# A change to a kernel

A Trainium2 kernel in Tile for eight cores. Each change is traced through the code before it is run; then its result is given, and at the end why.

## The inputs

From the reference program:

~~~python
kernel_name = 'mk_adaln_d2_jaxref_r8_3ee3b4'
~~~

The reference program's inputs, by name, type and shape, before any split over the cores:

~~~text
L0_attn_x: bfloat16 [1, 2048, 256]
L0_attn_Wq: bfloat16 [256, 256]
L0_attn_bq: bfloat16 [256]
L0_attn_Wk: bfloat16 [256, 256]
L0_attn_bk: bfloat16 [256]
L0_attn_Wv: bfloat16 [256, 256]
L0_attn_bv: bfloat16 [256]
L0_ffn_router_w: bfloat16 [8, 256]
L0_ffn_gate_w: bfloat16 [8, 256, 176]
L0_ffn_up_w: bfloat16 [8, 256, 176]
L0_ffn_down_w: bfloat16 [8, 176, 256]
L0_ffn_s_gate_w: bfloat16 [256, 352]
L0_ffn_s_gate_b: bfloat16 [352]
L0_ffn_s_up_w: bfloat16 [256, 352]
L0_ffn_s_up_b: bfloat16 [352]
L0_ffn_s_down_w: bfloat16 [352, 256]
L0_ffn_s_down_b: bfloat16 [256]
L0_c: bfloat16 [1, 256]
L0_wmod: bfloat16 [256, 1536]
L1_attn_A_l: bfloat16 [32, 32]
L1_attn_r_l: bfloat16 [1]
L1_attn_B_l: bfloat16 [32, 32]
L1_attn_C_l: bfloat16 [32, 32]
L1_ffn_weight: bfloat16 [256, 256]
L1_ffn_bias: bfloat16 [256]
L1_c: bfloat16 [1, 256]
L1_wmod: bfloat16 [256, 1536]
~~~

## The kernel

This version passes the check below. Parts that the changes do not touch are left out, as marked.

~~~python
import numpy as np
import concourse.bass as bass
import concourse.tile as tile
from concourse import mybir
F32 = mybir.dt.float32
BF = mybir.dt.bfloat16
ALU = mybir.AluOpType
ACT = mybir.ActivationFunctionType
AX = mybir.AxisListType
ET = mybir.EngineType
LIMIT = float((4 * 64) ** 2)
P = 128
CORES = [list(range(8))]
def input_shard_spec():
    return {"L0_attn_x": (None, ("core_a", "core_b", "hbm"), None)}
class K:
    def __init__(self, tc, ins, outs):
        self.tc, self.nc, self.ins, self.out = tc, tc.nc, ins, outs[0]
    def early_loads(self):
        nc, ins, w = self.nc, self.ins, self.w
        warm = w.tile([P, 1], F32, name="warm")
        nc.vector.memset(warm[:], 0.0)
        self.xt = w.tile([P, 2, 256], BF, name="xt")
        nc.sync.dma_start(out=self.xt[:], in_=ins["L0_attn_x"][0].rearrange("(s p) f -> p s f", p=P))
        self.wmod = [w.tile([P, 2, 1536], BF, name=f"wmod{l}") for l in range(2)]
        self.wm = [ins[f"L{l}_wmod"].rearrange("(k p) f -> p k f", p=P) for l in range(2)]
        self.c = [w.tile([P, 2], BF, name=f"c{l}") for l in range(2)]
# ... lines 28 to 30 left out
        def wload(name, key):
            t = w.tile([P, 2, 256], BF, name=name)
            nc.sync.dma_start(out=t[:], in_=ins[key].rearrange("(k p) f -> p k f", p=P))
            return t
        def col(key):
            t = w.tile([P, 2], BF, name=key + "_c")
            nc.sync.dma_start(out=t[:], in_=ins[key].rearrange("(k p) -> p k", p=P))
            return t
# ... lines 39 to 42 left out
        self.mhalf = w.tile([P, 2], F32, name="mhalf")
        nc.gpsimd.memset(self.mhalf[:], -0.5)
        self.ones = w.tile([P, P], BF, name="ones")
        nc.gpsimd.memset(self.ones[:], 1.0)
        self.idb = w.tile([P, P], BF, name="idb")
        nc.gpsimd.affine_select(out=self.idb[:], in_=self.ones[:], pattern=[[1, P]], compare_op=ALU.is_equal, fill=0.0, base=0, channel_multiplier=-1)
        junk = self.op.tile([P, 512], F32, tag="O", name="junk")
        for _ in range(34):
            nc.tensor.matmul(out=junk[:, 0:128], lhsT=self.ones[:], rhs=self.ones[:], start=True, stop=True)
        d = w.tile([P, 2, 4], BF, name="m4d")
        nc.gpsimd.affine_select(out=d[:], in_=self.ones[:, 0:8].rearrange("p (a i) -> p a i", a=2), pattern=[[-64, 2], [-16, 4]], compare_op=ALU.is_ge, fill=0.0, base=0, channel_multiplier=1)
        e = w.tile([P, 2, 4], BF, name="m4e")
        nc.gpsimd.affine_select(out=e[:], in_=d[:], pattern=[[64, 2], [16, 4]], compare_op=ALU.is_ge, fill=0.0, base=15, channel_multiplier=-1)
        m4 = w.tile([P, 4], BF, name="m4s")
        nc.gpsimd.tensor_tensor(out=m4[:], in0=e[:, 0, :], in1=e[:, 1, :], op=ALU.add)
        self.m4 = w.tile([P, 4, P], BF, name="m4")
        nc.vector.tensor_copy(out=self.m4[:], in_=m4[:].unsqueeze(2).to_broadcast([P, 4, P]))
        self.vk = w.tile([P, 2, 273], BF, name="vk")
        nc.gpsimd.memset(self.vk[:], 1.0)
        self.vmine = self.vk[:, :, 0:272].rearrange("p t (h d) -> p t h d", h=16)
        hd = w.tile([P, 8], BF, name="hd0")
        nc.gpsimd.affine_select(out=hd[:], in_=self.ones[:, 0:8], pattern=[[-16, 8]], compare_op=ALU.is_ge, fill=0.0, base=0, channel_multiplier=1)
        self.heads = w.tile([P, 8], BF, name="heads")
        nc.gpsimd.affine_select(out=self.heads[:], in_=hd[:], pattern=[[16, 8]], compare_op=ALU.is_ge, fill=0.0, base=15, channel_multiplier=-1)
        self.bkb, self.bqb = bk, bq
    def mid_loads(self):
        nc, ins, w = self.nc, self.ins, self.w
        nc.sync.dma_start(out=self.wmod[0][:, :, 512:1536], in_=self.wm[0][:, :, 512:1536])
        self.bv_r = self.row("L0_attn_bv")
        nc.sync.dma_start(out=self.c[1][:], in_=ins["L1_c"][0].rearrange("(k p) -> p k", p=P))
        self.rw = w.tile([8, 256], BF, name="rw")
        nc.sync.dma_start(out=self.rw[:], in_=ins["L0_ffn_router_w"][:, :])
    def row(self, key, n=256):
        t = self.w.tile([P, n], BF, name=key + "_r")
        self.nc.sync.dma_start(out=t[:], in_=self.ins[key].rearrange("(o f) -> o f", o=1).to_broadcast([P, n]))
        return t
    def late_loads(self):
        nc, ins, w = self.nc, self.ins, self.w
# ... lines 81 to 83 left out
        self.abc = w.tile([32, 3, 32], BF, name="abc")
# ... lines 85 to 87 left out
        self.fw = w.tile([P, 2, 256], BF, name="fw")
# ... lines 89 to 95 left out
        self.sel = w.tile([8, 11, P], BF, name="sel")
# ... lines 97 to 100 left out
        self.flag = w.tile([P, 1], F32, name="flag")
# ... lines 102 to 106 left out
        gw = ins["L0_ffn_gate_w"].rearrange("e (k p) i -> p k e i", p=P)
        uw = ins["L0_ffn_up_w"].rearrange("e (k p) i -> p k e i", p=P)
# ... lines 109 to 111 left out
    def dw_load(self):
        nc, ins = self.nc, self.ins
        nc.sync.dma_start(out=self.dw[:, 0:11, :], in_=ins["L0_ffn_down_w"].rearrange("e i f -> (e i) f").rearrange("(c p) f -> p c f", p=P))
        sd = ins["L0_ffn_s_down_w"]
        nc.sync.dma_start(out=self.dw[:, 11:13, :], in_=sd[0:256, :].rearrange("(c p) f -> p c f", p=P))
        nc.sync.dma_start(out=self.dw[0:96, 13, :], in_=sd[256:352, :])
    def pads(self):
        nc, w = self.nc, self.w
        self.gw = w.tile([P, 2, 1792], BF, name="gw")
        self.uw = w.tile([P, 2, 1792], BF, name="uw")
        self.dw = w.tile([P, 14, 256], BF, name="dw")
        self.sb = w.tile([P, 2, 384], BF, name="sbias")
# ... lines 124 to 127 left out
        self.idf = w.tile([P, P], F32, name="idf")
        nc.gpsimd.tensor_copy(out=self.idf[:], in_=self.idb[:])
        self.cb = [w.tile([P, 14, P], BF, name=f"cb{T}") for T in range(2)]
        for T in range(2):
            nc.gpsimd.memset(self.cb[T][:, 11:14, :], 0.5)
    def mod_prep(self, l):
        nc, w = self.nc, self.w
        c = self.c[l]
        th = w.tile([P, 2], F32, name=f"mt{l}")
        nc.scalar.activation(out=th[:], in_=c[:], func=ACT.Tanh, scale=0.5)
        nc.gpsimd.tensor_scalar(out=th[:], in0=th[:], scalar1=1.0, scalar2=0.5, op0=ALU.add, op1=ALU.mult)
        s = w.tile([P, 2], F32, name=f"ms{l}")
        nc.gpsimd.tensor_tensor(out=s[:], in0=th[:], in1=c[:], op=ALU.mult)
        hl = w.tile([P, 2, 2], BF, name=f"mhl{l}")
        nc.gpsimd.tensor_copy(out=hl[:, :, 0], in_=s[:])
        nc.gpsimd.tensor_tensor(out=hl[:, :, 1], in0=s[:], in1=hl[:, :, 0], op=ALU.subtract)
        return hl
    def mod_cols(self, l, hl, blocks, name):
        nc, w = self.nc, self.w
        n = len(blocks)
        ps = self.misc([P, n, 2, 2], F32)
# ... lines 149 to 153 left out
        o = w.tile([P, n, 2], F32, name=name)
# ... lines 155 to 157 left out
    def mod_bcast(self, l, hl):
        nc, w = self.nc, self.w
        hb = w.tile([P, 2, 2, P], BF, name=f"mhb{l}")
        nc.gpsimd.tensor_copy(out=hb[:], in_=hl[:].unsqueeze(3).to_broadcast([P, 2, 2, P]))
        return hb
    def mod_row(self, l, hb, b, nm, lo=True):
        nc, w = self.nc, self.w
        ps = self.misc([P, 256], F32)
        o = w.tile([P, 256], F32, name=nm)
        self.rows[nm] = o
# ... lines 168 to 177 left out
    def clamp_gate(self, t, name):
        nc, w = self.nc, self.w
        s = w.tile(list(t.shape), F32, name=name + "_s")
        nc.vector.tensor_scalar(out=s[:], in0=t, scalar1=0.0, scalar2=2.0, op0=ALU.is_ge, op1=ALU.mult)
        m = w.tile(list(t.shape), F32, name=name + "_m")
        nc.vector.scalar_tensor_tensor(out=m[:], in0=t, scalar=-1.0, in1=t, op0=ALU.mult, op1=ALU.max)
        nc.vector.tensor_scalar(out=m[:], in0=m[:], scalar1=0.25, scalar2=None, op0=ALU.max)
        o = w.tile(list(t.shape), F32, name=name)
        nc.vector.scalar_tensor_tensor(out=o[:], in0=s[:], scalar=-1.0, in1=m[:], op0=ALU.add, op1=ALU.mult)
        return o
    def stats(self, tiles, tag):
        nc, s = self.nc, self.s
        n = len(tiles)
        st = s.tile([P, n, 6], F32, tag=tag + "st", name=tag + "st")
        mv = s.tile([P, n, 2], F32, tag=tag + "mv", name=tag + "mv")
        for i in range(n):
            nc.vector.bn_stats(out=st[:, i, :], in_=tiles[i])
            nc.vector.bn_aggr(out=mv[:, i, :], in_=st[:, i, :])
        return mv, self.rstd(mv, n, tag)
    def rstd(self, mv, n, tag):
        nc, s = self.nc, self.s
        rs = s.tile([P, n], F32, tag=tag + "rs", name=tag + "rs")
        ve = s.tile([P, n], F32, tag=tag + "ve", name=tag + "ve")
        nc.vector.tensor_scalar(out=ve[:], in0=mv[:, :, 1], scalar1=1e-5, scalar2=None, op0=ALU.add)
        nc.gpsimd.tensor_tensor(out=rs[:], in0=ve[:], in1=self.mhalf[:, 0:n], op=ALU.pow)
        return rs
    def norm(self, out, in_, mv, rs, i):
        self.nc.vector.tensor_scalar(out=out, in0=in_, scalar1=mv[:, i, 0:1], scalar2=rs[:, i:i + 1], op0=ALU.subtract, op1=ALU.mult)
    def misc(self, shape, dt):
        return self.mp.tile(shape, dt, tag="m", name="misc")
    def big(self, shape, dt):
        return self.sp.tile(shape, dt, tag="S", name="big")
    def prep(self):
        nc, s, w = self.nc, self.s, self.w
        self.xn = w.tile([P, 2, 256], BF, name="xn")
# ... lines 213 to 215 left out
        self.bk = w.tile([P, 2], F32, name="bkf")
        nc.gpsimd.tensor_copy(out=self.bk[:], in_=self.bkb[:])
        self.bq = w.tile([P, 2], F32, name="bqf")
# ... lines 219 to 224 left out
        hT = w.tile([P, 2, 256], BF, name="hT")
        nc.vector.tensor_scalar(out=hT[:, 0, :], in0=pt[0][:], scalar1=m0c[:, 1, 0:1], scalar2=m0c[:, 0, 0:1], op0=ALU.mult, op1=ALU.add)
        nc.scalar.activation(out=hT[:, 1, :], in_=pt[1][:], func=ACT.Identity, scale=m0c[:, 1, 1:2], bias=m0c[:, 0, 1:2])
        self.kmine = w.tile([P, 2, 2, P], BF, name="kmine")
        qt = w.tile([P, 2, 256], BF, name="qt")
        self.Q = [[w.tile([P, 4, P], BF, name=f"Q{T}{c}") for c in range(2)] for T in range(2)]
        def proj(ps, wt, fo):
            for k in range(2):
                nc.tensor.matmul(out=ps, lhsT=wt[:, k, fo * P:(fo + 1) * P], rhs=hT[:, k, :], start=(k == 0), stop=(k == 1))
        def expand(eng, T, c):
            eng.tensor_tensor(out=self.Q[T][c][:], in0=qt[:, c, T * P:(T + 1) * P].unsqueeze(1).to_broadcast([P, 4, P]),
                              in1=self.m4[:], op=ALU.mult)
        pk = [self.misc([P, 256], F32) for _ in range(2)]
        pq = [self.op.tile([P, 512], F32, tag="O", name="pq") for _ in range(2)]
# ... lines 239 to 245 left out
        def values():
            for t in range(2):
                pv = self.misc([P, 256], F32)
                for k in range(2):
                    nc.tensor.matmul(out=pv[:], lhsT=hT[:, k, t * P:(t + 1) * P], rhs=self.wv[:, k, :], start=(k == 0), stop=(k == 1))
                nc.vector.tensor_copy(out=self.vmine[:, t, :, 0:16], in_=pv[:].rearrange("p (h d) -> p h d", d=16))
        def norms(t, out):
            sq = s.tile([P, 2, 256], BF, tag="sq", name="sq")
            nc.vector.tensor_tensor(out=sq[:] if t is qt else sq[:].rearrange("p c (j t) -> p j c t", j=2), in0=t[:], in1=t[:], op=ALU.mult)
            yield
            ps = self.misc([8, 2, 256], F32)
            for c in range(2):
                nc.tensor.matmul(out=ps[:, c, :], lhsT=self.heads[:], rhs=sq[:, c, :], start=True, stop=True)
            nc.vector.tensor_reduce(out=out, in_=ps[:], axis=AX.X, op=ALU.max)
        def rest():
# ... lines 261 to 271 left out
            self.qm = w.tile([8, 2], F32, name="qmax")
# ... lines 273 to 277 left out
        self.values, self.rest = values, rest
        return hl
    def exchange(self):
        nc, w, tc = self.nc, self.w, self.tc
        self.ek = w.tile([P, 8, 512], BF, name="ek")
        self.ev = w.tile([P, 8, 546], BF, name="ev")
        self.every = w.tile([32, 8, 256], BF, name="every")
        self.evo = [w.tile([P, 8, 256], BF, name=f"evo{T}") for T in range(2)]
        self.ccx = tc.collective(replica_groups=CORES, shared_outs=[self.ek[:], self.ev[:], self.every[:], self.evo[0][:], self.evo[1][:]], sems=5)
        cc = self.cc = self.ccx.__enter__()
        self.bcast(0, self.ek, self.kmine[:].rearrange("p j c t -> p (j c t)"))
        self.values()
    def own_slot(self):
        nc = self.nc
        nc.sync.dma_start(out=self.ek[:, bass.ds(self.pid, 1), :], in_=self.ek[:, 7:8, :])
        nc.sync.dma_start(out=self.ev[:, bass.ds(self.pid, 1), :], in_=self.ev[:, 7:8, :])
    def kv(self, slot, j):
        if slot < 0:
            return (lambda c: self.kmine[:, j, c, :]), (lambda h: self.vmine[:, j, h, :])
        kk = self.ek[:, slot, :].rearrange("p (j c t) -> p j c t", j=2, c=2)
        vv = self.ev[:, slot, :].rearrange("p (j d) -> p j d", j=2)[:, :, 0:272].rearrange("p j (h d) -> p j h d", h=16)
        return (lambda c: kk[:, j, c, :]), (lambda h: vv[:, j, h, :])
    def scores(self, st):
        nc, T, c = self.nc, st["T"], st["c"]
        kf, st["vf"] = self.kv(st["slot"], st["j"])
        S = st["S"] = self.sp.tile([P, 8, P], F32, tag="S", name="S")
        for n in (2, 4) if self.idle else (4,):
            for i in range(2):
                rows = slice(64 * i, 64 * i + 64)
                nc.tensor.matmul(out=S[:, 4 * i:4 * i + n, :], lhsT=kf(c)[rows], rhs=self.Q[T][c][rows, 0:n, :], start=True, stop=True, skip_group_check=True)
    def exp(self, st):
        pe = st["pe"] = self.s.tile([P, 8, P], BF, tag="pexp", name="pexp", bufs=4)
        self.nc.scalar.activation(out=pe[:], in_=st["S"][:], func=ACT.Exp, scale=0.25)
    def av(self, st):
        nc, T, c = self.nc, st["T"], st["c"]
        if st["first"]:
            self.O[T] = self.op.tile([P, 512], F32, tag="O", name="O")
        O = self.O[T][:, 0:272].rearrange("p (h d) -> p h d", h=16)
# ... lines 316 to 318 left out
        if st["last"]:
# ... lines 320 to 323 left out
            if c == 1 and st["done"] is not None:
                st["done"]()
    def pump(self):
        self.cols = 0
        for g in list(self.bg):
            if g[1] > 1:
                g[1] -= 1
                continue
            try:
                g[1] = next(g[0]) or 1
            except StopIteration:
                self.bg.remove(g)
        self.idle = self.cols < 200
    def attention(self, steps):
        n = len(steps)
        self.scores(steps[0])
        self.exp(steps[0])
        for i in range(n):
            if i == 20:
                self.bg.append([self.down_prep(), 1])
            if i == 3:
                next(self.late)
                self.late_loads()
            if i == 14:
                self.bg.append([self.bound(), 1])
            if i == self.late_at:
                self.bg.append([self.late, 1])
            nxt = steps[i + 1] if i + 1 < n else None
            if nxt:
                self.scores(nxt)
            if self.unsafe is not None and self.clean:
                self.guard([steps[i - 1]["pe"], steps[i]["pe"], nxt["S"]])
            if i > 0:
                self.av(steps[i - 1])
            self.pump()
            if nxt:
                self.exp(nxt)
        self.av(steps[-1])
    def bound(self):
        nc, s, w = self.nc, self.s, self.w
        km = s.tile([8, 2], F32, tag="km", name="km")
# ... lines 365 to 367 left out
        kx = s.tile([8, 1], F32, tag="kx", name="kx")
# ... lines 369 to 372 left out
        mx = s.tile([1, 1], F32, tag="kmx", name="kmx")
        nc.vector.tensor_reduce(out=mx[:], in_=px[:], axis=AX.X, op=ALU.max)
        flag = w.tile([1, 1], mybir.dt.int32, name="unsafe")
# ... lines 376 to 378 left out
    def guard(self, pending):
        nc, s, w, tc = self.nc, self.s, self.w, self.tc
        rv, self.unsafe = self.unsafe, None
        with tc.If(rv > 0):
            nc.vector.tensor_copy(out=self.ek[:, 7, :], in_=self.kmine[:].rearrange("p j c t -> p (j c t)"))
            nc.vector.tensor_copy(out=self.ev[:, 7, :], in_=self.vk[:].rearrange("p j d -> p (j d)"))
            mx = w.tile([P, 2, 2, 2, 4, P], BF, name="gmx")
            acc = s.tile([P, 2, 272], F32, tag="hid", name="gacc")
# ... lines 387 to 391 left out
            def fetch(n):
                kc = s.tile([P, 2, P], BF, tag="uc2", name="gkc")
                nc.gpsimd.tensor_copy(out=kc[:], in_=ek[:, bass.ds(n, 1), :].rearrange("p o (c t) -> p (o c) t", c=2))
                return kc
            def scores(kc, T, c, g):
                S = self.misc([P, 4, P], F32)
                rows = slice(64 * g, 64 * g + 64)
                nc.tensor.matmul(out=S[:], lhsT=kc[rows, c, :], rhs=self.Q[T][c][rows, :, :], start=True, stop=True)
                return S
            with tc.For_i(0, 16) as n:
                kc = fetch(n)
                for T, c, g in combos:
                    S = scores(kc, T, c, g)
                    nc.vector.tensor_tensor(out=mx[:, T, c, g], in0=S[:], in1=mx[:, T, c, g], op=ALU.max)
            for T, c, g in combos:
                row = s.tile([1, 4, P], BF, tag="sg4", name="grow")
# ... lines 408 to 411 left out
            with tc.For_i(0, 16) as n:
                kc = fetch(n)
                vc = s.tile([P, 16, 17], BF, tag="gvc", name="gvc", bufs=1)
                nc.gpsimd.tensor_copy(out=vc[:].rearrange("p h d -> p (h d)"), in_=ev[:, bass.ds(n, 1), 0:272].rearrange("p o d -> p (o d)"))
                for T, c, g in combos:
                    S = scores(kc, T, c, g)
                    pf = s.tile([P, 4, P], F32, tag="th4", name="gpf")
                    nc.vector.tensor_tensor(out=pf[:], in0=S[:], in1=mx[:, T, c, g], op=ALU.subtract)
                    pe = s.tile([P, 4, P], BF, tag="sg4", name="gpe")
# ... lines 421 to 427 left out
            for T in range(2):
                O = acc[:, T, :].rearrange("p (h d) -> p h d", h=16)
                rec = s.tile([P, 16], F32, tag="rec16", name="grec")
                nc.vector.reciprocal(out=rec[:], in_=O[:, :, 16])
                t = s.tile([P, 16, 16], F32, tag="att16", name="gatt")
# ... lines 433 to 445 left out
    def finish_half(self, T, c):
        nc, s, w = self.nc, self.s, self.w
        O = self.O[T][:, 0:272].rearrange("p (h d) -> p h d", h=16)
        if c != 1:
            self.x1[T] = w.tile([P, 256], F32, name=f"x1_{T}")
            self.st1[T] = w.tile([P, 1 if c is None else 2, 6], F32, name=f"st1_{T}")
        n = 16 if c is None else 8
        c = c or 0
        hs, fs = slice(8 * c, 8 * c + n), slice(P * c, P * c + 16 * n)
        rec = s.tile([P, n], F32, tag=f"rec{n}", name="rec")
        nc.vector.reciprocal(out=rec[:], in_=O[:, hs, 16])
        t = s.tile([P, n, 16], F32, tag=f"att{n}", name="att")
        nc.vector.tensor_tensor(out=t[:], in0=O[:, hs, 0:16], in1=rec[:].unsqueeze(2).to_broadcast([P, n, 16]), op=ALU.mult)
        x1 = self.x1[T]
        nc.vector.tensor_tensor(out=x1[:, fs], in0=t[:].rearrange("p h d -> p (h d)"), in1=self.ga0[:, fs], op=ALU.mult)
        nc.vector.tensor_tensor(out=x1[:, fs], in0=x1[:, fs], in1=self.base[T][:, fs], op=ALU.add)
        nc.vector.bn_stats(out=self.st1[T][:, c, :], in_=x1[:, fs])
    def ffn(self, T, tail):
        nc, s, w = self.nc, self.s, self.w
        x1 = self.x1[T]
        t = "tb"[tail]
        mv = s.tile([P, 1, 2], F32, tag="fmv", name="fmv")
        nc.vector.bn_aggr(out=mv[:, 0, :], in_=self.st1[T][:])
        rs = self.rstd(mv, 1, "f")
        xn = s.tile([P, 256], F32, tag="fxn", name="fxn")
        self.norm(xn[:], x1[:], mv, rs, 0)
        x1s = w.tile([P, 256], F32, name=f"x1s_{T}")
        nc.gpsimd.tensor_tensor(out=x1s[:], in0=x1[:], in1=self.R3[:], op=ALU.add)
        if tail:
            self.spin(10)
        else:
            yield 4
        pt = [self.misc([P, P], F32) for _ in range(2)]
        hf = s.tile([P, 2, P], F32, tag="hf", name="hf")
        hb = s.tile([P, 2, P], BF, tag="hb", name="hb")
# ... lines 481 to 483 left out
        for c in range(2):
            sc, bi = self.m0c2[:, 1, c:c + 1], self.m0c2[:, 0, c:c + 1]
            if tail and c == 1:
                nc.scalar.activation(out=hf[:, c, :], in_=pt[c][:], func=ACT.Identity, scale=sc, bias=bi)
            else:
                nc.vector.tensor_scalar(out=hf[:, c, :], in0=pt[c][:], scalar1=sc, scalar2=bi, op0=ALU.mult, op1=ALU.add)
            if tail:
                nc.vector.tensor_copy(out=hb[:, c, :], in_=hf[:, c, :])
        if tail:
            self.spin(3)
        else:
            nc.vector.tensor_copy(out=hb[:], in_=hf[:])
            yield 2
        hid = s.tile([P, 14, P], BF, tag="hid", name="hid")
        cn = s.tile([P, 8], F32, tag="cn", name="cn")
        cb = self.cb[T]
        def logits():
            pl = self.misc([P, 8], F32)
            self.cols += 256
            for c in range(2):
                nc.tensor.matmul(out=pl[:], lhsT=hf[:, c, :], rhs=self.rT[:, c, :], start=(c == 0), stop=(c == 1))
            return pl
        def route(pl):
            lg = s.tile([P, 8], F32, tag="lg", name="lg")
            nc.vector.tensor_copy(out=lg[:], in_=pl[:])
            mx = s.tile([P, 8], F32, tag="mx", name="mx")
            nc.vector.max(out=mx[:], in_=lg[:])
            dl = s.tile([P, 8], F32, tag="dl", name="dl")
            nc.vector.tensor_scalar(out=dl[:], in0=lg[:], scalar1=mx[:, 0:1], scalar2=None, op0=ALU.subtract)
            return lg, mx, dl
        def route2(lg, mx, dl):
            el = s.tile([P, 8], F32, tag="el", name="el")
            nc.scalar.activation(out=el[:], in_=dl[:], func=ACT.Exp)
            ce = s.tile([P, 8], F32, tag="ce", name="ce")
            den = s.tile([P, 1], F32, tag="den", name="den")
            nc.vector.scalar_tensor_tensor(out=ce[:], in0=lg[:], scalar=mx[:, 1:2], in1=el[:], op0=ALU.is_ge, op1=ALU.mult, accum_out=den[:])
            rd = s.tile([P, 1], F32, tag="rd", name="rd")
            nc.vector.reciprocal(out=rd[:], in_=den[:])
            nc.vector.tensor_scalar(out=cn[:], in0=ce[:], scalar1=rd[:], scalar2=None, op0=ALU.mult)
        def route_t():
            pc = self.op.tile([8, 512], F32, tag="O", name="pc")[:, 0:P]
            nc.tensor.transpose(out=pc, in_=cn[:], identity=self.idf[:])
            cT = s.tile([8, P], BF, tag="cT", name="cT")
            nc.vector.tensor_copy(out=cT[:], in_=pc)
            return cT
        def select(a, n, cT):
            pb = self.misc([P, n, P], F32) if tail else self.op.tile([P, 4, P], F32, tag="O", name="pb")[:, 0:n, :]
            for j in range(n):
                nc.tensor.matmul(out=pb[:, j, :], lhsT=self.sel[:, a + j, :], rhs=cT[:], start=True, stop=True)
            if tail:
                nc.scalar.copy(out=cb[:, a:a + n, :], in_=pb[:])
            else:
                nc.vector.tensor_copy(out=cb[:, a:a + n, :], in_=pb)
        def gate_up(ch, pg, pu, halves=(0, 1)):
            sh = ch >= 11
            self.cols += 256 * len(halves)
            for u in halves:
                wt, ps = ((self.gw, pg), (self.uw, pu))[u]
                for k in range(2):
                    nc.tensor.matmul(out=ps, lhsT=wt[:, k, ch * P:(ch + 1) * P], rhs=hb[:, k, :], start=(k == 0), stop=(k == 1 and not sh))
                if sh:
                    nc.tensor.matmul(out=ps, lhsT=self.sb[:, u, (ch - 11) * P:(ch - 10) * P], rhs=self.ones[:], start=False, stop=True)
        def act(a, n, pg, pu):
            m = 4 if tail else 2
            th = s.tile([P, n, P], F32, tag=f"th{m}", name="th")
            nc.scalar.activation(out=th[:], in_=pg, func=ACT.Tanh, scale=0.5)
            uc = s.tile([P, n, P], BF, tag=f"uc{m}", name="uc")
            if tail:
                nc.scalar.copy(out=uc[:], in_=pu)
            sg = s.tile([P, n, P], BF, tag=f"sg{m}", name="sg")
            nc.vector.scalar_tensor_tensor(out=sg[:], in0=th[:], scalar=1.0, in1=pg, op0=ALU.add, op1=ALU.mult)
            if tail and a == 11:
                nc.vector.scalar_tensor_tensor(out=hid[:, a:a + n, :], in0=sg[:], scalar=0.5, in1=uc[:], op0=ALU.mult, op1=ALU.mult)
            elif tail:
                nc.vector.tensor_tensor(out=hid[:, a:a + n, :], in0=sg[:], in1=uc[:], op=ALU.mult)
            else:
                nc.vector.tensor_tensor(out=uc[:], in0=sg[:], in1=pu, op=ALU.mult)
                nc.gpsimd.tensor_tensor(out=hid[:, a:a + n, :], in0=uc[:], in1=cb[:, a:a + n, :], op=ALU.mult)
        def scale(a, n):
            nc.vector.tensor_tensor(out=hid[:, a:a + n, :], in0=hid[:, a:a + n, :], in1=cb[:, a:a + n, :], op=ALU.mult)
        def down(pd, ch, i):
            self.cols += 256
            nc.tensor.matmul(out=pd, lhsT=hid[:, ch, :], rhs=self.dw[:, ch, :], start=(i == 0), stop=(i == 13))
        pd = self.op.tile([P, 512], F32, tag="O", name="pd")[:, 0:256] if tail else None
        if tail:
            done = 0
            def group(a, n):
                pg = self.big([P, 2, 4, P], F32)
                for j in range(n):
                    gate_up(a + j, pg[:, 0, j, :], pg[:, 1, j, :])
                return pg[:, 0, 0:n, :], pg[:, 1, 0:n, :]
            def down_group(a, n):
                nonlocal done
                for ch in range(a, a + n):
                    down(pd, ch, done)
                    done += 1
            pl = logits()
            g11 = group(11, 3)
            route2(*route(pl))
            act(11, 3, *g11)
            g0 = group(0, 4)
            self.tail = True
            yield 1
            cT = route_t()
            act(0, 4, *g0)
            g4 = group(4, 4)
            select(0, 4, cT)
            down_group(11, 3)
            scale(0, 4)
            yield 1
            select(4, 4, cT)
            act(4, 4, *g4)
            g8 = group(8, 3)
            scale(4, 4)
            down_group(0, 4)
            select(8, 3, cT)
            act(8, 3, *g8)
            down_group(4, 4)
            yield 1
            scale(8, 3)
            down_group(8, 3)
        else:
            tiles = {}
            def chunk(ch):
                a = ch - ch % 2
                if ch % 2 == 0:
                    tiles[a] = self.misc([P, 2, 2, P], F32)
                gate_up(ch, tiles[a][:, 0, ch % 2, :], tiles[a][:, 1, ch % 2, :])
            def pair(a):
                act(a, 2, tiles[a][:, 0], tiles[a][:, 1])
            chunk(12)
            yield 1
# ... lines 616 to 654 left out
            pd = self.op.tile([P, 512], F32, tag="O", name="pd")[:, 0:256]
            order = [12, 13] + list(range(12))
            for i, ch in enumerate(order):
# ... lines 658 to 660 left out
                if i % 3 == 1:
                    yield 1
            pc = self.misc([P, 2, 256], F32)
            self.cols += 1024
            for i in range(2):
                for c in range(2):
                    nc.tensor.matmul(out=pc[:, i, :], lhsT=self.m1b[:, i, c, :], rhs=self.bw[:, c, :], start=(c == 0), stop=(c == 1))
            self.C4 = w.tile([P, 256], F32, name="C4")
            nc.vector.tensor_tensor(out=self.R4[:], in0=pc[:, 0, :], in1=self.R4[:], op=ALU.add)
            nc.vector.tensor_copy(out=self.C4[:], in_=pc[:, 1, :])
            self.a_down = True
            while not self.tail:
                yield 1
        x2 = w.tile([P, 256], F32, name=f"x2_{T}")
        nc.vector.tensor_tensor(out=x2[:], in0=pd, in1=x1s[:], op=ALU.add)
        if T == 0:
            yield from self.mix_first(x2)
        else:
            yield from self.mix_rest(x2)
    def mix_first(self, x2):
        nc, s, w = self.nc, self.s, self.w
        mv, rs = self.stats([x2[:]], "f")
        xn = s.tile([P, 256], BF, tag="fxm", name="fxm")
        self.norm(xn[:], x2[:], mv, rs, 0)
        hm = s.tile([P, 256], F32, tag="hm", name="hm")
        nc.gpsimd.tensor_tensor(out=hm[:], in0=xn[:], in1=self.cap1[:], op=ALU.mult)
        h3 = w.tile([P, 256], BF, name="h3")
        nc.gpsimd.tensor_tensor(out=h3[:], in0=hm[:], in1=self.sa1[:], op=ALU.add)
        self.bcast(2, self.every, h3[0:32, :])
        b3 = w.tile([P, 256], F32, name="b3_0")
        xg = s.tile([P, 256], F32, tag="fxg", name="fxg")
        nc.gpsimd.tensor_tensor(out=b3[:], in0=x2[:], in1=self.G2[:], op=ALU.add)
        nc.gpsimd.tensor_tensor(out=xg[:], in0=xn[:], in1=self.G1[:], op=ALU.mult)
        nc.gpsimd.tensor_tensor(out=b3[:], in0=b3[:], in1=xg[:], op=ALU.add)
        yield 1
        mh = w.tile([P, 2, P], BF, name="mh")
        pm = self.misc([P, 2, P], F32)
        for c in range(2):
            nc.tensor.matmul(out=pm[:, c, :], lhsT=h3[:, c * P:(c + 1) * P], rhs=self.MT[:], start=True, stop=True)
        nc.vector.tensor_copy(out=mh[:], in_=pm[:])
        yield 1
        uw = s.tile([32, 2, 256], BF, tag="uw32", name="uw32")
        pu = self.misc([32, 2, 256], F32)
        for i in range(2):
            nc.tensor.matmul(out=pu[:, i, :], lhsT=self.abcT[:, 1 + i, :], rhs=self.every[:, 0, :], start=True, stop=True)
        nc.scalar.copy(out=uw[:, 0, :], in_=pu[:, 0, :])
        nc.vector.tensor_copy(out=uw[:, 1, :], in_=pu[:, 1, :])
        att = w.tile([P, 2, 256], BF, name="att1")
        attr = self.attr = w.tile([P, 2, 256], BF, name="attr")
        ps = [self.misc([P, 256], F32) for c in range(2)]
        for c in range(2):
            nc.tensor.matmul(out=ps[c][:], lhsT=uw[:, 0, c * P:(c + 1) * P], rhs=uw[:, 1, :], start=True, stop=True)
        for o, rows in ((attr, self.rga), (att, (self.ga1, self.ga1z))):
            for c in range(2):
                nc.vector.scalar_tensor_tensor(out=o[:, c, :], in0=ps[c][:], scalar=0.0, in1=rows[c][:], op0=ALU.max, op1=ALU.mult)
        pc = self.misc([P, 2, 256], F32)
        for i in range(2):
            for c in range(2):
                nc.tensor.matmul(out=pc[:, i, :], lhsT=self.m1b[:, 2 + i, c, :], rhs=attr[:, c, :], start=(c == 0), stop=(c == 1))
        nc.vector.tensor_tensor(out=self.G2r[:], in0=pc[:, 0, :], in1=self.G2[:], op=ALU.add)
        nc.vector.tensor_tensor(out=self.GC[:], in0=pc[:, 1, :], in1=self.G1[:], op=ALU.add)
        yield 1
        pa = self.misc([P, 256], F32)
        for c in range(2):
            nc.tensor.matmul(out=pa[:], lhsT=mh[:, c, :], rhs=att[:, c, :], start=(c == 0), stop=(c == 1))
        x3 = w.tile([P, 256], F32, name="x3_0")
        nc.vector.tensor_tensor(out=x3[:], in0=pa[:], in1=b3[:], op=ALU.add)
        yield from self.last(0, x3)
    def scaled_t(self, x, b, tag):
        nc = self.nc
        pt = [self.misc([P, P], F32) for _ in range(2)]
        o = self.s.tile([P, 2, P], BF, tag=tag, name=tag)
        for c in range(2):
            nc.tensor.transpose(out=pt[c][:], in_=x[:, c * P:(c + 1) * P], identity=self.idf[:])
        nc.scalar.mul(out=o[:, 1, :], in_=pt[1][:], mul=self.m1c[:, b, 1:2])
        nc.vector.tensor_scalar(out=o[:, 0, :], in0=pt[0][:], scalar1=self.m1c[:, b, 0:1], scalar2=None, op0=ALU.mult)
        return o
    def mix_rest(self, x2):
        nc, s, w = self.nc, self.s, self.w
        st = s.tile([P, 6], F32, tag="fst", name="fst")
        mv = s.tile([P, 1, 2], F32, tag="fmv", name="fmv")
        nc.vector.bn_stats(out=st[:], in_=x2[:])
        D = s.tile([P, 256], F32, tag="fxg", name="fxg")
        nc.gpsimd.tensor_tensor(out=D[:], in0=x2[:], in1=self.G1[:], op=ALU.mult)
        mh = self.scaled_t(x2, 5, "hb")
        nc.vector.bn_aggr(out=mv[:, 0, :], in_=st[:])
        rs = self.rstd(mv, 1, "f")
        b3 = w.tile([P, 256], F32, name="b3_1")
        nc.gpsimd.tensor_tensor(out=b3[:], in0=x2[:], in1=self.G2r[:], op=ALU.add)
        pa = self.misc([P, 256], F32)
        for c in range(2):
            nc.tensor.matmul(out=pa[:], lhsT=mh[:, c, :], rhs=self.attr[:, c, :], start=(c == 0), stop=(c == 1))
        nc.vector.scalar_tensor_tensor(out=D[:], in0=self.GC[:], scalar=mv[:, 0, 0:1], in1=D[:], op0=ALU.mult, op1=ALU.subtract)
        yield 1
        nc.vector.tensor_tensor(out=D[:], in0=pa[:], in1=D[:], op=ALU.subtract)
        x3 = w.tile([P, 256], F32, name="x3_1")
        nc.vector.scalar_tensor_tensor(out=x3[:], in0=D[:], scalar=rs[:, 0:1], in1=b3[:], op0=ALU.mult, op1=ALU.add)
        yield from self.last(1, x3)
    def last(self, T, x3):
        nc, s, w = self.nc, self.s, self.w
        st = s.tile([P, 6], F32, tag="fst", name="fst")
        mv = s.tile([P, 1, 2], F32, tag="fmv", name="fmv")
# ... lines 763 to 766 left out
        x3s = w.tile([P, 256], F32, name=f"x3s_{T}")
        nc.gpsimd.tensor_tensor(out=x3s[:], in0=x3[:], in1=self.R4[:], op=ALU.add)
        po = self.misc([P, 256], F32)
        for c in range(2):
            nc.tensor.matmul(out=po[:], lhsT=hb[:, c, :], rhs=self.bw[:, c, :], start=(c == 0), stop=(c == 1))
        E = s.tile([P, 256], F32, tag="fxg", name="E4")
        nc.vector.tensor_scalar(out=E[:], in0=self.C4[:], scalar1=mv[:, 0, 0:1], scalar2=None, op0=ALU.mult)
        yield 1
        nc.vector.tensor_tensor(out=E[:], in0=po[:], in1=E[:], op=ALU.subtract)
        fin = w.tile([P, 256], BF, name=f"fin{T}")
        nc.vector.scalar_tensor_tensor(out=fin[:], in0=E[:], scalar=rs[:, 0:1], in1=x3s[:], op0=ALU.mult, op1=ALU.add)
        self.gather(T, fin)
    def spin(self, n):
        junk = self.big([P, 512], F32)
        for _ in range(n):
            self.nc.tensor.matmul(out=junk[:], lhsT=self.ones[:], rhs=self.gw[:, 0, 0:512], start=True, stop=True)
    def bcast(self, i, every, src):
        sem = self.cc.sems[i]
        self.cc.remote_dma_broadcast_einops(every[:], src, remote_sem=sem, repeat="R p f -> S p R f")
        self.cc.wait_inc(sem, 16, acquire=[every[:]])
    def gather(self, T, fin):
        self.bcast(3 + T, self.evo[T], fin[:])
        o = self.out[0].rearrange("(r t p) f -> t p r f", t=2, p=P)
        self.nc.sync.dma_start(out=o[T], in_=self.evo[T][:])
    def late_prep(self, hl0):
        nc, w, s = self.nc, self.w, self.s
        self.rows = {}
        hb = self.mod_bcast(0, hl0)
        hl = self.mod_prep(1)
# ... lines 796 to 798 left out
        yield from self.mod_row(0, hb, 2, "ga0r")
        self.ga0 = self.clamp_gate(self.rows["ga0r"][:], "ga0")
        yield from self.mod_row(0, hb, 0, "sa0", False)
        yield from self.mod_row(0, hb, 1, "ca0", False)
        sa, ca = self.rows["sa0"], self.rows["ca0"]
        R1 = w.tile([P, 256], F32, name="R1")
        R2 = w.tile([P, 256], F32, name="R2")
# ... lines 806 to 808 left out
        self.base = [w.tile([P, 256], F32, name=f"base{T}") for T in range(2)]
# ... lines 810 to 821 left out
        self.rT = w.tile([P, 2, 8], F32, name="rT")
# ... lines 823 to 827 left out
        self.m1c = w.tile([P, 6, 2], F32, name="m1c")
# ... lines 829 to 831 left out
        self.m1b = w.tile([P, 4, 2, P], BF, name="m1b")
# ... lines 833 to 841 left out
        self.cap1 = w.tile([P, 256], F32, name="cap1")
# ... lines 843 to 845 left out
        self.ga1 = self.clamp_gate(self.rows["ga1r"][:], "ga1")
        yield 1
        self.G1 = w.tile([P, 256], F32, name="G1")
        self.G2 = w.tile([P, 256], F32, name="G2")
        nc.gpsimd.tensor_tensor(out=self.G1[:], in0=self.cap1[:], in1=self.ga1[:], op=ALU.mult)
        nc.gpsimd.tensor_tensor(out=self.G2[:], in0=self.sa1[:], in1=self.ga1[:], op=ALU.mult)
        self.ga1z = w.tile([P, 256], F32, name="ga1z")
# ... lines 853 to 856 left out
        self.R4 = w.tile([P, 256], F32, name="R4")
        nc.gpsimd.tensor_tensor(out=self.R4[:], in0=self.fb_r[:], in1=gb1[:], op=ALU.mult)
        ab = w.tile([P, 2], F32, name="absum")
        nc.vector.tensor_reduce(out=ab[:], in_=self.fw[:], axis=AX.X, op=ALU.add, apply_absolute_value=True)
        al = w.tile([P, 2], F32, name="alpha")
        nc.vector.scalar_tensor_tensor(out=al[:], in0=ab[:], scalar=1.0 / 256.0, in1=gbc[:], op0=ALU.mult, op1=ALU.mult)
        sg = w.tile([P, 2, 256], BF, name="sgnw")
# ... lines 864 to 866 left out
        self.rf = w.tile([P, 1], F32, name="rf")
        nc.gpsimd.tensor_copy(out=self.rf[:], in_=self.r_r[:])
        self.abcT = w.tile([32, 3, 32], BF, name="abcT")
# ... lines 870 to 875 left out
        self.bw = w.tile([P, 2, 256], BF, name="bwT")
        nc.vector.tensor_copy(out=self.bw[:].rearrange("p c (k o) -> p c k o", k=2), in_=pt[:])
        self.rga = [w.tile([P, 256], F32, name=f"rga{c}") for c in range(2)]
        nc.gpsimd.tensor_scalar(out=self.rga[0][:], in0=self.ga1[:], scalar1=self.rf[:, 0:1], scalar2=None, op0=ALU.mult)
        nc.gpsimd.tensor_scalar(out=self.rga[1][:], in0=self.ga1z[:], scalar1=self.rf[:, 0:1], scalar2=None, op0=ALU.mult)
        self.G2r = w.tile([P, 256], F32, name="G2r")
        self.GC = w.tile([P, 256], F32, name="GC")
        mt = w.tile([P, P], BF, name="MTA")
        nf = w.tile([P, 1], F32, name="nflag")
# ... lines 885 to 888 left out
    def down_prep(self):
        nc, w = self.nc, self.w
        self.R3 = w.tile([P, 256], F32, name="R3")
        nc.gpsimd.tensor_tensor(out=self.R3[:], in0=self.sdb_r[:], in1=self.gb0[:], op=ALU.mult)
        for ch in range(14):
            nc.vector.tensor_tensor(out=self.dw[:, ch, :], in0=self.dw[:, ch, :], in1=self.gb0[:], op=ALU.mult)
            yield 1
    def run(self):
        tc, nc = self.tc, self.nc
        with tc.sbuf_pool(name="w", bufs=1) as self.w, tc.sbuf_pool(name="s", bufs=2) as self.s, \
             tc.psum_pool(name="sp", bufs=2) as self.sp, tc.psum_pool(name="op", bufs=2) as self.op, \
             tc.psum_pool(name="mp", bufs=2) as self.mp, \
             tc.manual_schedule():
            w = self.w
            self.O = [None, None]
            self.early_loads()
            self.mid_loads()
            self.pid = nc.sync.partition_id()
            hl = self.prep()
            self.exchange()
            late = self.late_prep(hl)
            rest = self.rest()
            next(rest)
            self.bg = [[rest, 1]]
            self.x1, self.st1 = [None, None], [None, None]
            def start_a():
                self.bg.append([self.ffn(0, False), 1])
            steps = []
            own = [(-1, j) for j in range(2)]
            rem = [(s, j) for s in range(7) for j in range(2)]
            for T, ks, first, last, done in ((1, own, True, False, None), (0, own, True, False, None), (0, rem, False, True, start_a), (1, rem, False, True, None)):
                for i, (slot, j) in enumerate(ks):
                    for c in range(2):
                        steps.append(dict(T=T, slot=slot, j=j, c=c, first=(first and i == 0 and c == 0), last=(last and i == len(ks) - 1), done=done))
            self.late, self.late_at = late, 5
            self.a_down = False
            self.idle, self.cols, self.unsafe, self.clean = True, 0, None, False
            self.tail = False
            self.attention(steps)
            def drain(g):
                try:
                    next(g)
                    return True
                except StopIteration:
                    return False
            b = self.ffn(1, True)
            rest = [g[0] for g in self.bg]
            while not self.a_down:
                rest = [g for g in rest if drain(g)]
            self.bg = [[g, 1] for g in rest]
            while drain(b):
                self.pump()
            while self.bg:
                self.pump()
            self.ccx.__exit__(None, None, None)
def kernel(tc, ins, outs):
    K(tc, ins, outs).run()
~~~

## The check

Each version is built for the chip and then run in the instruction-level simulator with its race detector on. The run must end, and the outputs must be finite and agree with the reference within bounds. A version can fail by a data race, a semaphore race, a deadlock, NaN or inf, wrong values, a read of memory that it has not written, or a refusal by the build. The simulator fills memory that was never written with NaN and refuses most reads of bytes that still belong to an earlier tile. Tile gives a tile its slot at its first write; tiles of one tag take their slots in the order in which the code first writes them, while other ready work may be reordered; a deadlock over slots is found when the kernel is built.

## Change 1, to the kernel above

~~~diff
--- before.py
+++ after.py
@@ -443,6 +443,8 @@
             nc.vector.memset(pending[0][:], 1.0)
             nc.vector.memset(pending[1][:], 1.0)
             nc.vector.memset(pending[2][:], 0.0)
+    def a(self):
+        next(self.first, None)
     def finish_half(self, T, c):
         nc, s, w = self.nc, self.s, self.w
         O = self.O[T][:, 0:272].rearrange("p (h d) -> p h d", h=16)
@@ -467,13 +469,15 @@
         mv = s.tile([P, 1, 2], F32, tag="fmv", name="fmv")
         nc.vector.bn_aggr(out=mv[:, 0, :], in_=self.st1[T][:])
         rs = self.rstd(mv, 1, "f")
+        if tail:
+            self.a()
         xn = s.tile([P, 256], F32, tag="fxn", name="fxn")
         self.norm(xn[:], x1[:], mv, rs, 0)
         x1s = w.tile([P, 256], F32, name=f"x1s_{T}")
-        nc.gpsimd.tensor_tensor(out=x1s[:], in0=x1[:], in1=self.R3[:], op=ALU.add)
         if tail:
-            self.spin(10)
+            self.spin(6)
         else:
+            nc.gpsimd.tensor_tensor(out=x1s[:], in0=x1[:], in1=self.R3[:], op=ALU.add)
             yield 4
         pt = [self.misc([P, P], F32) for _ in range(2)]
         hf = s.tile([P, 2, P], F32, tag="hf", name="hf")
@@ -491,6 +495,8 @@
                 nc.vector.tensor_copy(out=hb[:, c, :], in_=hf[:, c, :])
         if tail:
             self.spin(3)
+            self.a()
+            nc.gpsimd.tensor_tensor(out=x1s[:], in0=x1[:], in1=self.R3[:], op=ALU.add)
         else:
             nc.vector.tensor_copy(out=hb[:], in_=hf[:])
             yield 2
@@ -521,7 +527,7 @@
             nc.vector.reciprocal(out=rd[:], in_=den[:])
             nc.vector.tensor_scalar(out=cn[:], in0=ce[:], scalar1=rd[:], scalar2=None, op0=ALU.mult)
         def route_t():
-            pc = self.op.tile([8, 512], F32, tag="O", name="pc")[:, 0:P]
+            pc = self.misc([8, P], F32)[:] if tail else self.op.tile([8, 512], F32, tag="O", name="pc")[:, 0:P]
             nc.tensor.transpose(out=pc, in_=cn[:], identity=self.idf[:])
             cT = s.tile([8, P], BF, tag="cT", name="cT")
             nc.vector.tensor_copy(out=cT[:], in_=pc)
@@ -543,7 +549,7 @@
                     nc.tensor.matmul(out=ps, lhsT=wt[:, k, ch * P:(ch + 1) * P], rhs=hb[:, k, :], start=(k == 0), stop=(k == 1 and not sh))
                 if sh:
                     nc.tensor.matmul(out=ps, lhsT=self.sb[:, u, (ch - 11) * P:(ch - 10) * P], rhs=self.ones[:], start=False, stop=True)
-        def act(a, n, pg, pu):
+        def act(a, n, pg, pu, between=None):
             m = 4 if tail else 2
             th = s.tile([P, n, P], F32, tag=f"th{m}", name="th")
             nc.scalar.activation(out=th[:], in_=pg, func=ACT.Tanh, scale=0.5)
@@ -552,6 +558,8 @@
                 nc.scalar.copy(out=uc[:], in_=pu)
             sg = s.tile([P, n, P], BF, tag=f"sg{m}", name="sg")
             nc.vector.scalar_tensor_tensor(out=sg[:], in0=th[:], scalar=1.0, in1=pg, op0=ALU.add, op1=ALU.mult)
+            if between:
+                between()
             if tail and a == 11:
                 nc.vector.scalar_tensor_tensor(out=hid[:, a:a + n, :], in0=sg[:], scalar=0.5, in1=uc[:], op0=ALU.mult, op1=ALU.mult)
             elif tail:
@@ -566,7 +574,7 @@
             nc.tensor.matmul(out=pd, lhsT=hid[:, ch, :], rhs=self.dw[:, ch, :], start=(i == 0), stop=(i == 13))
         pd = self.op.tile([P, 512], F32, tag="O", name="pd")[:, 0:256] if tail else None
         if tail:
-            done = 0
+            done, cts = 0, []
             def group(a, n):
                 pg = self.big([P, 2, 4, P], F32)
                 for j in range(n):
@@ -580,26 +588,24 @@
             pl = logits()
             g11 = group(11, 3)
             route2(*route(pl))
-            act(11, 3, *g11)
             g0 = group(0, 4)
-            self.tail = True
-            yield 1
-            cT = route_t()
+            act(11, 3, *g11, between=lambda: cts.append(route_t()))
+            (cT,) = cts
             act(0, 4, *g0)
             g4 = group(4, 4)
             select(0, 4, cT)
             down_group(11, 3)
+            self.a()
             scale(0, 4)
-            yield 1
-            select(4, 4, cT)
             act(4, 4, *g4)
             g8 = group(8, 3)
+            select(4, 4, cT)
             scale(4, 4)
             down_group(0, 4)
+            act(8, 3, *g8)
             select(8, 3, cT)
-            act(8, 3, *g8)
             down_group(4, 4)
-            yield 1
+            self.a()
             scale(8, 3)
             down_group(8, 3)
         else:
@@ -680,6 +686,7 @@
     def mix_first(self, x2):
         nc, s, w = self.nc, self.s, self.w
         mv, rs = self.stats([x2[:]], "f")
+        yield 1
         xn = s.tile([P, 256], BF, tag="fxm", name="fxm")
         self.norm(xn[:], x2[:], mv, rs, 0)
         hm = s.tile([P, 256], F32, tag="hm", name="hm")
@@ -687,17 +694,17 @@
         h3 = w.tile([P, 256], BF, name="h3")
         nc.gpsimd.tensor_tensor(out=h3[:], in0=hm[:], in1=self.sa1[:], op=ALU.add)
         self.bcast(2, self.every, h3[0:32, :])
+        yield 1
         b3 = w.tile([P, 256], F32, name="b3_0")
         xg = s.tile([P, 256], F32, tag="fxg", name="fxg")
         nc.gpsimd.tensor_tensor(out=b3[:], in0=x2[:], in1=self.G2[:], op=ALU.add)
         nc.gpsimd.tensor_tensor(out=xg[:], in0=xn[:], in1=self.G1[:], op=ALU.mult)
         nc.gpsimd.tensor_tensor(out=b3[:], in0=b3[:], in1=xg[:], op=ALU.add)
-        yield 1
         mh = w.tile([P, 2, P], BF, name="mh")
         pm = self.misc([P, 2, P], F32)
         for c in range(2):
             nc.tensor.matmul(out=pm[:, c, :], lhsT=h3[:, c * P:(c + 1) * P], rhs=self.MT[:], start=True, stop=True)
-        nc.vector.tensor_copy(out=mh[:], in_=pm[:])
+        nc.scalar.copy(out=mh[:], in_=pm[:])
         yield 1
         uw = s.tile([32, 2, 256], BF, tag="uw32", name="uw32")
         pu = self.misc([32, 2, 256], F32)
@@ -710,16 +717,17 @@
         ps = [self.misc([P, 256], F32) for c in range(2)]
         for c in range(2):
             nc.tensor.matmul(out=ps[c][:], lhsT=uw[:, 0, c * P:(c + 1) * P], rhs=uw[:, 1, :], start=True, stop=True)
-        for o, rows in ((attr, self.rga), (att, (self.ga1, self.ga1z))):
-            for c in range(2):
-                nc.vector.scalar_tensor_tensor(out=o[:, c, :], in0=ps[c][:], scalar=0.0, in1=rows[c][:], op0=ALU.max, op1=ALU.mult)
+        for c in range(2):
+            nc.vector.scalar_tensor_tensor(out=attr[:, c, :], in0=ps[c][:], scalar=0.0, in1=self.rga[c][:], op0=ALU.max, op1=ALU.mult)
+        yield 1
+        for c in range(2):
+            nc.vector.scalar_tensor_tensor(out=att[:, c, :], in0=ps[c][:], scalar=0.0, in1=(self.ga1, self.ga1z)[c][:], op0=ALU.max, op1=ALU.mult)
         pc = self.misc([P, 2, 256], F32)
         for i in range(2):
             for c in range(2):
                 nc.tensor.matmul(out=pc[:, i, :], lhsT=self.m1b[:, 2 + i, c, :], rhs=attr[:, c, :], start=(c == 0), stop=(c == 1))
         nc.vector.tensor_tensor(out=self.G2r[:], in0=pc[:, 0, :], in1=self.G2[:], op=ALU.add)
         nc.vector.tensor_tensor(out=self.GC[:], in0=pc[:, 1, :], in1=self.G1[:], op=ALU.add)
-        yield 1
         pa = self.misc([P, 256], F32)
         for c in range(2):
             nc.tensor.matmul(out=pa[:], lhsT=mh[:, c, :], rhs=att[:, c, :], start=(c == 0), stop=(c == 1))
@@ -745,6 +753,7 @@
         mh = self.scaled_t(x2, 5, "hb")
         nc.vector.bn_aggr(out=mv[:, 0, :], in_=st[:])
         rs = self.rstd(mv, 1, "f")
+        self.a()
         b3 = w.tile([P, 256], F32, name="b3_1")
         nc.gpsimd.tensor_tensor(out=b3[:], in0=x2[:], in1=self.G2r[:], op=ALU.add)
         pa = self.misc([P, 256], F32)
@@ -777,9 +786,10 @@
         nc.vector.scalar_tensor_tensor(out=fin[:], in0=E[:], scalar=rs[:, 0:1], in1=x3s[:], op0=ALU.mult, op1=ALU.add)
         self.gather(T, fin)
     def spin(self, n):
-        junk = self.big([P, 512], F32)
+        if self.junk is None:
+            self.junk = self.op.tile([P, 512], F32, tag="O", name="junk2")
         for _ in range(n):
-            self.nc.tensor.matmul(out=junk[:], lhsT=self.ones[:], rhs=self.gw[:, 0, 0:512], start=True, stop=True)
+            self.nc.tensor.matmul(out=self.junk[:], lhsT=self.ones[:], rhs=self.gw[:, 0, 0:512], start=True, stop=True)
     def bcast(self, i, every, src):
         sem = self.cc.sems[i]
         self.cc.remote_dma_broadcast_einops(every[:], src, remote_sem=sem, repeat="R p f -> S p R f")
@@ -923,23 +933,16 @@
             self.late, self.late_at = late, 5
             self.a_down = False
             self.idle, self.cols, self.unsafe, self.clean = True, 0, None, False
-            self.tail = False
+            self.tail, self.junk = False, None
             self.attention(steps)
-            def drain(g):
-                try:
-                    next(g)
-                    return True
-                except StopIteration:
-                    return False
-            b = self.ffn(1, True)
-            rest = [g[0] for g in self.bg]
+            (self.first,) = [g[0] for g in self.bg]
             while not self.a_down:
-                rest = [g for g in rest if drain(g)]
-            self.bg = [[g, 1] for g in rest]
-            while drain(b):
-                self.pump()
-            while self.bg:
-                self.pump()
+                next(self.first)
+            self.tail = True
+            for _ in self.ffn(1, True):
+                pass
+            for _ in self.first:
+                pass
             self.ccx.__exit__(None, None, None)
 def kernel(tc, ins, outs):
     K(tc, ins, outs).run()
~~~

### Trace

1. Hunks, in order.
 - New `a()`: `next(self.first, None)` advances the T=0 generator by one stage.
 - `ffn` head: `self.a()` after `rstd`; `spin(10)` becomes `spin(6)`; the tail write of `x1s` moves behind `spin(3)` and a second `a()`.
 - `route_t`: the tail `pc` moves from tag O to tag m.
 - `act`: a `between` callback after the write of `sg`.
 - Tail body: `route_t` runs inside `act(11, ...)`, two `a()` calls replace yields, `select` and `act` change order.
 - `mix_first`: new yields after `stats`, after `bcast` and between `attr` and `att`; two yields removed; `mh` copied on ScalarE.
 - `mix_rest`: `self.a()` after `rstd`.
 - `spin`: `junk` moves from tag S to one O tile, `junk2`.
 - `run`: `self.first` is unpacked from `self.bg`; `tail` is set before `ffn(1, True)`; the T=0 remainder is drained last.

2. Does `(self.first,) = ...` find exactly one generator? There are 8 + 56 = 64 steps. `start_a` fires at the `av` of step 35. `down_prep` enters at i = 20 and needs 15 advances, so it ends near i = 34. `bound` enters at 14, and `late` at 5. The yields of `rest`, `bound` and most of `late_prep` are left out, so their ends cannot be counted. T=0 itself cannot finish, since `while not self.tail: yield 1` holds it. Nothing printed contradicts one survivor.

3. Stages of `self.first`, run by hand. It starts at the `while not self.tail` yield.
 - a1: `x2`, `stats`.
 - a2: `norm`, `h3`, `bcast(2)`.
 - a3: `b3`, `pm`, `mh`.
 - a4: `pu`, `uw`, `ps[0]`, `ps[1]`, `attr`.
 - a5, in `mix_rest`: `att`, `pc`, `G2r`, `GC`, `pa`, `x3`, then `last(0)` up to its yield.

 Do `mix_rest`'s operands exist in time? `attr` comes from a4; `G2r` and `GC` come from a5, ahead of `b3` and the `self.GC` operation. `C4` is written before `a_down`. All names are bound and written first.

4. Tag O has two slots. Before the tail, T=0's `pd` holds one; a1 reads it in `x2`. `junk2` is first written by `spin(6)` after a1 and last by `spin(3)`. Tail `pd` is first written in `down_group(11, 3)`. Tail `pc` and `pb` are misc tiles. At most two O tiles are live, so the move of `junk` closes.

5. Tag S has two slots of 4 KiB, two banks each. `g11` and `g0` are written together; `g4` needs `g11`, which `act(11)` has read; `g8` needs `g0`, read by `act(0)`. Inside `act(11)`, `route_t` reads `cn`, which `route2` has already written, and needs no S slot. This closes.

6. `cb` and `hid`: `select(4, 4)` precedes `scale(4, 4)`, and `select(8, 3)` precedes `scale(8, 3)`. `act(8, 3)` may now precede its `select`, since tail `act` reads no `cb`. `down` starts at count 0 and stops at 13: 3 + 4 + 4 + 3 = 14. The accumulation is whole.

7. SBUF tags with two buffers. `fmv`/`frs`: ffn(1)'s and `mix_first`'s pairs overlap, two live. Later `mix_rest`'s and `last(0)`'s overlap; `last(1)`'s comes after `mix_rest`'s last use at `x3`. `fxg`: `mix_rest`'s `D` and `last(0)`'s `E` overlap, and `D` is finished before `last(1)`. These close on the printed lines; lines 763 to 766 are left out.

8. Operand legality: `nc.scalar.copy(out=mh[:], in_=pm[:])` is ScalarE reading PSUM and writing SBUF. The Trainium skill's PSUM page allows that read. `x1s` on gpsimd has only SBUF operands. `pc` of [8, 128] F32 is 512 bytes per partition, within a bank.

9. Tag m has two one-bank slots. The tail sequence is `pt[0]`, `pt[1]`, `pl`, `pc`, `pb(0)`, `pm`, `pb(4)`, `pb(8)`, `pu`, `ps[0]`, `ps[1]`. Up to `pu`, each is read before two newer tiles need its slot. In a4 `pu` is copied out into `uw` before `ps` is written, so `ps[0]` and `ps[1]` take both slots.

10. When are the `ps` slots released? The first reader is the `attr` loop in a4. The new `yield 1` follows it. The second reader, `out=att[:, c, :], in0=ps[c][:]`, is in a5. After a4 the tail writes `scale(8, 3)`, `down_group(8, 3)`, `x2`, and enters `mix_rest`: `bn_stats`, `D`, then `mh = self.scaled_t(x2, 5, "hb")`. Only afterwards come `bn_aggr`, `rstd` and `self.a()`. `scaled_t` asks for `pt = [self.misc([P, P], F32) for _ in range(2)]` while both m slots are still owed to `att`.

11. Is that a cycle? The transpose into `pt[0]` needs a slot, so it waits for an `att` operation on VectorE. In code order VectorE has first `nc.vector.tensor_scalar(out=o[:, 0, :], in0=pt[0][:], ...)`, which waits for that transpose. The `att` operations stand behind it on the same engine. The Trainium skill's TensorE page calls VectorE strict FIFO, so in code order the cycle is: transpose, `tensor_scalar`, `att`, slot, transpose.

12. Could the order be broken? The `att` operations are ready once `ps` is written, so a scheduler that lifts ready work over a blocked vector instruction would escape. The kernel runs under `tc.manual_schedule()`, whose name suggests the written order per engine is kept; no line shown settles it.

 Does the earlier version rely on such lifting? There `pa` of `mix_rest` is held over a yield while `last(0)` needs misc tiles. Only one slot is held there, so even if the left-out lines use `scaled_t`, `pt[0]` gets the other slot and its vector reader frees it. VectorE is never blocked, and later `D` releases `pa`. So that case needs no reordering on one engine. Here both slots are held, which is different.

13. Semaphores: `bcast` keeps one semaphore per index (2, 3, 4). `gather(1)` now comes before `gather(0)`, on separate semaphores and buffers, the same on every core. `self.every` is read in a4 after `wait_inc(..., acquire=[every[:]])`. This closes.

14. Weighing: names, values, the O and S tags and semaphores hold. The one fault found is `ps[0]` and `ps[1]` held across the new yield while `scaled_t` needs two m tiles ahead of `att` on VectorE. If per-engine code order is kept, the build finds a slot deadlock. Only lifting `att` over the blocked `tensor_scalar` would save it. The forecast is a deadlock.

Verdict before the run: it deadlocks (chance of passing: 27 in 100).

### Result

The version deadlocked.

~~~text
concourse.bass_interp.DeadlockException: Deadlock detected!
Tile misc_2164 (needed by I-2167, InstMatmult from kernel.py::742) is waiting for a slot of tag 'm' of pool 'mp' (bufs=2); all of that tag's slots are held by misc_2147, misc_2148.
If the tiles on a line above must be live at the same time, raise bufs= for their tag or give some of them another tag.
Core 0, ins I-2168, InstMatmult from kernel.py::742 deadlocked waiting for instruction I-2167, InstMatmult from kernel.py::742 to start in instruction I-2168
Core 0, ins I-2169, InstActivation from kernel.py::743 deadlocked waiting for instruction I-2168, InstMatmult from kernel.py::742 to complete in instruction I-2169
Core 0, ins I-2169, InstActivation from kernel.py::743 deadlocked waiting for instruction I-2167, InstMatmult from kernel.py::742 to start in instruction I-2169
Core 0, ins I-2170, InstTensorScalarPtr from kernel.py::744 deadlocked waiting for instruction I-2167, InstMatmult from kernel.py::742 to complete in instruction I-2170
Core 0, ins I-2171, InstBNStatsAggregate from kernel.py::754 deadlocked waiting for instruction I-2170, InstTensorScalarPtr from kernel.py::744 to start in instruction I-2171
Core 0, ins I-2174, InstTensorScalarPtr from kernel.py::201 deadlocked waiting for instruction I-2171, InstBNStatsAggregate from kernel.py::754 to complete in instruction I-2174
Core 0, ins I-2175, InstTensorTensor from kernel.py::202 deadlocked waiting for instruction I-2174, InstTensorScalarPtr from kernel.py::201 to complete in instruction I-2175
Core 0, ins I-2176, InstTensorScalarPtr from kernel.py::724 deadlocked waiting for instruction I-2174, InstTensorScalarPtr from kernel.py::201 to start in instruction I-2176
Core 0, ins I-2177, InstTensorScalarPtr from kernel.py::724 deadlocked waiting for instruction I-2176, InstTensorScalarPtr from kernel.py::724 to start in instruction I-2177
Core 0, ins I-2179, InstMatmult from kernels/t
~~~

## Trying a fix

Steps 10 and 11 found this fault: `misc_2147` and `misc_2148` are `ps[0]` and `ps[1]`, `misc_2164` is `pt[0]` of `scaled_t`, and I-2170 blocks the `att` operation I-2176 through the VectorE entries between. Both `ps` readers must precede `yield 1`.

~~~diff
--- before.py
+++ after.py
@@ -720,7 +720,7 @@
         for c in range(2):
             nc.vector.scalar_tensor_tensor(out=attr[:, c, :], in0=ps[c][:], scalar=0.0, in1=self.rga[c][:], op0=ALU.max, op1=ALU.mult)
-        yield 1
         for c in range(2):
             nc.vector.scalar_tensor_tensor(out=att[:, c, :], in0=ps[c][:], scalar=0.0, in1=(self.ga1, self.ga1z)[c][:], op0=ALU.max, op1=ALU.mult)
+        yield 1
         pc = self.misc([P, 2, 256], F32)
         for i in range(2):
~~~

No m tile now lives across a4, so `scaled_t` gets slots whose readers already stand ahead. The stage count stays the same, and `G2r` and `GC` are still written in a5 before use. A hidden risk follows: `po` of `last(0)` stays held through `last(1)`, leaving one m slot; likely transposes in its left-out lines can take turns there, since different engines read them. Tags `fmv`, `frs` and `fxg` reach two live tiles each. A pass is likely. Chance of passing: 86 in 100.

The patched version passed the check.

The pass confirms that the tail builds with both `ps` readers ahead of the yield; it was not run on a chip. The patch cures the fault and gives up the deferral of `att` to a5. "Both `ps` readers must precede `yield 1`" is too strong: `self.a()` ahead of `scaled_t` would also put the reads first, though no run tested that. The forecast's transposes in `last` are a guess at left-out lines.

## Why change 1 failed

A stage of one generator may end with pool tiles still unread as long as nothing that the other generator writes before it resumes this one both waits for the slots they hold and stands ahead of their delayed reads. The rule comes from `bufs=2` on tag `m` and from written order on VectorE, which leaves a delayed read behind an earlier-written reader of a tile that has no slot. The original kernel read `ps` for `attr` and `att` in one stage, with no yield between.

On a chip. The build stops while the instructions are being ordered, so no program exists and nothing reaches a chip.

The trace in hindsight. Steps 9 to 11 decided it: the two `m` slots taken by `ps`, the `att` readers left behind the yield, and `scaled_t` asking for slots first. Recounted: five `self.a()` calls, 64 steps, 15 advances of `down_prep`, 14 `down` matmuls, two 4 KiB `S` slots.

Step 12 left open whether a scheduler might lift `att` over the blocked `tensor_scalar`, leaning on the name `manual_schedule`. The message settles that here: written order on the engine held. Step 2's single survivor rests on left-out lines of `rest`, `bound` and `late_prep`; the failing build got past that unpacking, since the tail had been traced. Step 7 left lines of `last` unread; the patched version's pass shows that they close no further cycle there.

To carry over. When a change puts a yield between two reads of a pool tile, list which tiles of the same tag the other generator writes before it resumes this one, and count the slots still held. With `bufs=2` and two held, a new tile closes a cycle if its reader, or anything else that waits for that tile, precedes the delayed reads on their engine. A new tile that holds up nothing ahead of those reads only waits for its slot.
